# Retuned per-unit cut tables that interleave gram, pick and MLP work on the tensor and scalar queues in steady-state and final tiles

A Trainium2 kernel in raw Bass, reviewed for correctness before it was run.

## The reference

~~~python
import numpy as np
import jax
import jax.numpy as jnp
def _softmax(x, axis=-1):
    return jax.nn.softmax(x, axis=axis)
def _gelu(x):
    return jax.nn.gelu(x, approximate=True)
def _silu(x):
    return jax.nn.silu(x)
def _sigmoid(x):
    return jax.nn.sigmoid(x)
def _layernorm(x, axis=-1, eps=1e-05):
    m = jnp.mean(x, axis=axis, keepdims=True)
    v = jnp.var(x, axis=axis, keepdims=True)
    return (x - m) / jnp.sqrt(v + eps)
def _scatter_add(tgt, idx, src, axis=0):
    return tgt.at[idx].add(src)
def _segment_sum(src, seg, n):
    return jax.ops.segment_sum(src, seg, n)
kernel_name = 'mk_dlrm_tower_d1_rec_r8_109305'
def setup_inputs(seed: int=0):
    np.random.seed(seed)
    _w = jnp.asarray
    def _rec_inputs():
        import jax
        import jax.numpy as jnp
        _tk = jax.random.key(seed)
        ids = jnp.stack([jax.random.randint(jax.random.fold_in(_tk, 200 + f), (2048,), 0, v, jnp.int32) for f, v in enumerate([1250, 1250, 12500, 12500, 12500, 12500, 1250, 1250, 1000, 1000, 1000, 125000, 1250, 1000, 1250, 1250, 12500, 12500, 1250, 1000, 12500, 1000, 12500, 1250, 1250, 1250])], axis=1)
        tbl_0 = 0.05 * jax.random.normal(jax.random.fold_in(_tk, 500 + 0), (1250, 128), jnp.float32)
        tbl_1 = 0.05 * jax.random.normal(jax.random.fold_in(_tk, 500 + 1), (1250, 128), jnp.float32)
        tbl_2 = 0.05 * jax.random.normal(jax.random.fold_in(_tk, 500 + 2), (12500, 128), jnp.float32)
        tbl_3 = 0.05 * jax.random.normal(jax.random.fold_in(_tk, 500 + 3), (12500, 128), jnp.float32)
        tbl_4 = 0.05 * jax.random.normal(jax.random.fold_in(_tk, 500 + 4), (12500, 128), jnp.float32)
        tbl_5 = 0.05 * jax.random.normal(jax.random.fold_in(_tk, 500 + 5), (12500, 128), jnp.float32)
        tbl_6 = 0.05 * jax.random.normal(jax.random.fold_in(_tk, 500 + 6), (1250, 128), jnp.float32)
        tbl_7 = 0.05 * jax.random.normal(jax.random.fold_in(_tk, 500 + 7), (1250, 128), jnp.float32)
        tbl_8 = 0.05 * jax.random.normal(jax.random.fold_in(_tk, 500 + 8), (1000, 128), jnp.float32)
        tbl_9 = 0.05 * jax.random.normal(jax.random.fold_in(_tk, 500 + 9), (1000, 128), jnp.float32)
        tbl_10 = 0.05 * jax.random.normal(jax.random.fold_in(_tk, 500 + 10), (1000, 128), jnp.float32)
        tbl_11 = 0.05 * jax.random.normal(jax.random.fold_in(_tk, 500 + 11), (125000, 128), jnp.float32)
        tbl_12 = 0.05 * jax.random.normal(jax.random.fold_in(_tk, 500 + 12), (1250, 128), jnp.float32)
        tbl_13 = 0.05 * jax.random.normal(jax.random.fold_in(_tk, 500 + 13), (1000, 128), jnp.float32)
        tbl_14 = 0.05 * jax.random.normal(jax.random.fold_in(_tk, 500 + 14), (1250, 128), jnp.float32)
        tbl_15 = 0.05 * jax.random.normal(jax.random.fold_in(_tk, 500 + 15), (1250, 128), jnp.float32)
        tbl_16 = 0.05 * jax.random.normal(jax.random.fold_in(_tk, 500 + 16), (12500, 128), jnp.float32)
        tbl_17 = 0.05 * jax.random.normal(jax.random.fold_in(_tk, 500 + 17), (12500, 128), jnp.float32)
        tbl_18 = 0.05 * jax.random.normal(jax.random.fold_in(_tk, 500 + 18), (1250, 128), jnp.float32)
        tbl_19 = 0.05 * jax.random.normal(jax.random.fold_in(_tk, 500 + 19), (1000, 128), jnp.float32)
        tbl_20 = 0.05 * jax.random.normal(jax.random.fold_in(_tk, 500 + 20), (12500, 128), jnp.float32)
        tbl_21 = 0.05 * jax.random.normal(jax.random.fold_in(_tk, 500 + 21), (1000, 128), jnp.float32)
        tbl_22 = 0.05 * jax.random.normal(jax.random.fold_in(_tk, 500 + 22), (12500, 128), jnp.float32)
        tbl_23 = 0.05 * jax.random.normal(jax.random.fold_in(_tk, 500 + 23), (1250, 128), jnp.float32)
        tbl_24 = 0.05 * jax.random.normal(jax.random.fold_in(_tk, 500 + 24), (1250, 128), jnp.float32)
        tbl_25 = 0.05 * jax.random.normal(jax.random.fold_in(_tk, 500 + 25), (1250, 128), jnp.float32)
        _rk = jax.random.fold_in(_tk, 7)
        r_dense_features = -0.000520686 + 1.00062 * jax.random.normal(jax.random.fold_in(_rk, 101), (2048, 128), jnp.float32)
        W_top1 = 0.0405887 * jax.random.normal(jax.random.fold_in(_tk, 801), (607, 512), jnp.float32)
        W_top2 = 0.0441942 * jax.random.normal(jax.random.fold_in(_tk, 802), (512, 256), jnp.float32)
        W_top3 = 0.0625 * jax.random.normal(jax.random.fold_in(_tk, 803), (256, 1), jnp.float32)
        b_top1 = jnp.zeros((512,), jnp.float32)
        b_top2 = jnp.zeros((256,), jnp.float32)
        return (r_dense_features, ids, tbl_0, tbl_1, tbl_2, tbl_3, tbl_4, tbl_5, tbl_6, tbl_7, tbl_8, tbl_9, tbl_10, tbl_11, tbl_12, tbl_13, tbl_14, tbl_15, tbl_16, tbl_17, tbl_18, tbl_19, tbl_20, tbl_21, tbl_22, tbl_23, tbl_24, tbl_25, W_top1, b_top1, W_top2, b_top2, W_top3)
    r_dense_features, ids, tbl_0, tbl_1, tbl_2, tbl_3, tbl_4, tbl_5, tbl_6, tbl_7, tbl_8, tbl_9, tbl_10, tbl_11, tbl_12, tbl_13, tbl_14, tbl_15, tbl_16, tbl_17, tbl_18, tbl_19, tbl_20, tbl_21, tbl_22, tbl_23, tbl_24, tbl_25, W_top1, b_top1, W_top2, b_top2, W_top3 = _rec_inputs()
    def _L0_rec_setup():
        import jax, jax.numpy as jnp
        import numpy as np
        F = 26
        B, D = (2048, 128)
        _IU0, _IU1 = np.triu_indices(F + 1, k=1)
        _IU0 = jnp.asarray(_IU0)
        _IU1 = jnp.asarray(_IU1)
        key = jax.random.key(seed)
        k1, k2 = jax.random.split(key)
        dense_features = jax.random.normal(k1, (B, D), dtype=jnp.float32)
        sparse_features = jax.random.normal(k2, (B, F, D), dtype=jnp.float32)
        return {'dense_features': dense_features, 'sparse_features': sparse_features}
    _L0_rec_all = _L0_rec_setup()
    _L0_rec_in = {k: v for k, v in _L0_rec_all.items() if k in ()}
    del _L0_rec_all
    return {'r_dense_features': r_dense_features, 'ids': ids, 'tbl_0': tbl_0, 'tbl_1': tbl_1, 'tbl_2': tbl_2, 'tbl_3': tbl_3, 'tbl_4': tbl_4, 'tbl_5': tbl_5, 'tbl_6': tbl_6, 'tbl_7': tbl_7, 'tbl_8': tbl_8, 'tbl_9': tbl_9, 'tbl_10': tbl_10, 'tbl_11': tbl_11, 'tbl_12': tbl_12, 'tbl_13': tbl_13, 'tbl_14': tbl_14, 'tbl_15': tbl_15, 'tbl_16': tbl_16, 'tbl_17': tbl_17, 'tbl_18': tbl_18, 'tbl_19': tbl_19, 'tbl_20': tbl_20, 'tbl_21': tbl_21, 'tbl_22': tbl_22, 'tbl_23': tbl_23, 'tbl_24': tbl_24, 'tbl_25': tbl_25, 'W_top1': W_top1, 'b_top1': b_top1, 'W_top2': W_top2, 'b_top2': b_top2, 'W_top3': W_top3}
def reference(r_dense_features, ids, tbl_0, tbl_1, tbl_2, tbl_3, tbl_4, tbl_5, tbl_6, tbl_7, tbl_8, tbl_9, tbl_10, tbl_11, tbl_12, tbl_13, tbl_14, tbl_15, tbl_16, tbl_17, tbl_18, tbl_19, tbl_20, tbl_21, tbl_22, tbl_23, tbl_24, tbl_25, W_top1, b_top1, W_top2, b_top2, W_top3):
    import jax
    import jax.numpy as jnp
    def _L0_rec_ref(dense_features, sparse_features):
        import jax, jax.numpy as jnp
        import numpy as np
        F = 26
        B, D = (2048, 128)
        _IU0, _IU1 = np.triu_indices(F + 1, k=1)
        _IU0 = jnp.asarray(_IU0)
        _IU1 = jnp.asarray(_IU1)
        combined = jnp.concatenate([dense_features[:, None, :], sparse_features], axis=1)
        interactions = jnp.einsum('bfd,bgd->bfg', combined, combined)
        interactions_flat = interactions[:, _IU0, _IU1]
        return jnp.concatenate([dense_features, interactions_flat], axis=1)
    e = jnp.stack([tbl_0[ids[:, 0]], tbl_1[ids[:, 1]], tbl_2[ids[:, 2]], tbl_3[ids[:, 3]], tbl_4[ids[:, 4]], tbl_5[ids[:, 5]], tbl_6[ids[:, 6]], tbl_7[ids[:, 7]], tbl_8[ids[:, 8]], tbl_9[ids[:, 9]], tbl_10[ids[:, 10]], tbl_11[ids[:, 11]], tbl_12[ids[:, 12]], tbl_13[ids[:, 13]], tbl_14[ids[:, 14]], tbl_15[ids[:, 15]], tbl_16[ids[:, 16]], tbl_17[ids[:, 17]], tbl_18[ids[:, 18]], tbl_19[ids[:, 19]], tbl_20[ids[:, 20]], tbl_21[ids[:, 21]], tbl_22[ids[:, 22]], tbl_23[ids[:, 23]], tbl_24[ids[:, 24]], tbl_25[ids[:, 25]]], axis=1)
    z = _L0_rec_ref(r_dense_features, e)
    z = z.reshape(z.shape[0], -1)
    h = jnp.concatenate([z, r_dense_features], axis=1)
    h = jnp.maximum(h @ W_top1 + b_top1, 0.0)
    h = jnp.maximum(h @ W_top2 + b_top2, 0.0)
    y = h @ W_top3
    return y
_drawn_inputs = setup_inputs
def setup_inputs(seed=0):
    import zlib
    import numpy as np
    out = dict(_drawn_inputs(seed))
    spreads = {'b_top1': (0.0, 0.1), 'b_top2': (0.0, 0.1)}
    factors = {}
    for name, (base, spread) in spreads.items():
        noise = np.random.default_rng([zlib.crc32(name.encode()), seed]).standard_normal(out[name].shape)
        drawn = base * np.exp(spread * noise) if base else spread * noise
        out[name] = jnp.asarray(drawn.astype(out[name].dtype))
    for name, factor in factors.items():
        out[name] = (out[name] * factor).astype(out[name].dtype)
    return out
~~~

## The kernel before

This version passed the check below.

~~~python
import numpy as np
import concourse.bass as bass
from concourse import mybir
from contextlib import ExitStack
F32 = mybir.dt.float32
F32R = mybir.dt.float32r
I32 = mybir.dt.int32
ACT = mybir.ActivationFunctionType
ALU = mybir.AluOpType
BATCH, DIM, TABLES = 2048, 128, 26
FEATURES = TABLES + 1
HID1, HID2 = 512, 256
PAIRS = FEATURES * (FEATURES - 1) // 2
P = 128
TILE, CHUNK_TILES, LAP_TILES = P, 2, 4
TILES = BATCH // TILE
CHUNK = TILE * CHUNK_TILES
CHUNKS = BATCH // CHUNK
LAPS = TILES // LAP_TILES
MEMBERS, GROUPS = 4, TILE // 4
CHUNK_GROUPS = GROUPS * CHUNK_TILES
GROUP_COLS = MEMBERS * FEATURES
BATCH_GROUPS = 4
GRAM_BATCHES = GROUPS // BATCH_GROUPS
PART_ROWS = 125
TURNS = [([8, 9], 8), ([10, 13], 8), ([19, 21], 8), ([0], 10)]
PICKED = [f for of_turn, _ in TURNS for f in of_turn]
PARTS_OF = {f: parts for of_turn, parts in TURNS for f in of_turn}
GATHERED = [f for f in range(TABLES) if f not in PICKED]
PLACE = {f: 1 + n for n, f in enumerate(GATHERED + PICKED)}
UNIT = 4
UNITS = [GATHERED[n:n + UNIT] for n in range(0, len(GATHERED), UNIT)]
NU = len(UNITS)
NT = len(TURNS)
MOST = max(len(of_turn) for of_turn, _ in TURNS)
PICK_ITEMS = [(turn, part) for turn, (_, parts) in enumerate(TURNS) for part in range(parts)]
PICKS = len(PICK_ITEMS)
PICK_END = [sum(parts for _, parts in TURNS[:turn + 1]) for turn in range(NT)]
PART_KINDS = sorted(set(PARTS_OF.values()))
RING = 3
PART_AT = {f: sum(PARTS_OF[g] for g in PICKED[:n]) for n, f in enumerate(PICKED)}
ALL_PARTS = sum(PARTS_OF[f] for f in PICKED)
SHIFTS = (FEATURES - 1) // 2
PAIR_TILES = 3
PAIR_F = FEATURES // PAIR_TILES
PAIR_ROWS = SHIFTS * PAIR_F
WRAP_F = FEATURES - SHIFTS
H1_TILES, H2_TILES = HID1 // P, HID2 // P
ACCS = H1_TILES + H2_TILES + 1
LAST_K = [PAIR_TILES] * H1_TILES + [H1_TILES - 1] * H2_TILES + [H2_TILES - 1]
MLP_ITEMS = [(acc, k) for acc in range(ACCS) for k in range(LAST_K[acc] + 1)]
FIRST_CUTS = dict(pick=[0, 7, 14, 21, 28, PICKS])
SECOND_CUTS = dict(gram=[0, 4, 8, 8, 8, GRAM_BATCHES], pick=[0, 4, 11, 18, 26, PICKS])
ODD_CUTS = dict(gram=[0, 1, 2, 4, 6, GRAM_BATCHES], pick=[0, 7, 14, 21, 28, PICKS])
EVEN_CUTS = dict(gram=[0, 3, 6, 8, 8, GRAM_BATCHES], mlp=[0, 4, 8, 12, 19, len(MLP_ITEMS)])
LAST_CUTS = dict(gram=[0, 2, 4, 6, 8, GRAM_BATCHES], mlp=[0, 0, 4, 11, 18, len(MLP_ITEMS)])
def merge(*lists):
    keyed = [((n + 0.5) / len(x), i, v) for i, x in enumerate(lists) for n, v in enumerate(x)]
    return [v for _, _, v in sorted(keyed, key=lambda k: k[:2])]
def events(t, j, u):
    cuts = (FIRST_CUTS if t == 0 else SECOND_CUTS if t == 1 else LAST_CUTS if t == TILES - 1
            else ODD_CUTS if j % 2 else EVEN_CUTS)
    items = dict(gram=range(GRAM_BATCHES), pick=range(PICKS), mlp=MLP_ITEMS)
    return [("unit", u)] + merge(*([(kind, n) for n in items[kind][at[u]:at[u + 1]]] for kind, at in cuts.items()))
def steps(emit, lap, tiles):
    for j in tiles:
        t = LAP_TILES * lap + j if isinstance(lap, int) else None
        for u in range(NU):
            for kind, which in events(t, j, u):
                if kind != "mlp" or t != 2:
                    emit(kind, which, lap, j)
def gram_tile(lap, j):
    return (lap, j - 1) if j else (lap - 1, LAP_TILES - 1)
def mlp_chunk(lap, j):
    return 2 * lap + (j + 1) // 2 - 2
def pick_chunk(lap, j):
    return 2 * lap + (j + 1) // 2, (j + 1) // 2 % 2
def build(nc, ids, picked_ids, x_t, tables, w_pairs, w_dense_a, w_dense_b, b1, w2, b2, w3, eye, row_of, out):
    ids_t = ids.rearrange("(t p) f -> t p f", p=P)
    picked_ids_c = picked_ids.rearrange("n (c m) -> c n m", m=CHUNK)
    x_tiles = x_t.rearrange("d (t p) -> t d p", p=TILE)
    x_chunks = x_t.rearrange("d (c n) -> c d n", n=CHUNK)
    out_v = out.rearrange("(c j s q) o -> c o s j q", j=CHUNK_TILES, s=MEMBERS, q=GROUPS)
    scratch = nc.dram_tensor("gram_scratch", [2, FEATURES + SHIFTS, FEATURES, MEMBERS, CHUNK_GROUPS], F32).ap()
    with ExitStack() as ctx:
        def sb(name, shape, dt=F32):
            return ctx.enter_context(nc.sbuf_tensor(name, shape, dt))
        def pb(name):
            return ctx.enter_context(nc.psum_tensor(name, [P, 512], F32))
        def sem(name):
            return ctx.enter_context(nc.semaphore(name))
        index = sb("index", [P, LAP_TILES, TABLES], I32)
        rows = sb("rows", [P, 2, len(GATHERED), DIM])
        x_tile = sb("x_tile", [P, 2, TILE])
        emb = sb("emb", [P, LAP_TILES, GROUPS, MEMBERS, FEATURES])
        halves = sb("halves", [PART_ROWS, 2, ALL_PARTS * DIM], F32R)
        row_sb = sb("row_sb", [PART_ROWS, len(PART_KINDS), max(PART_KINDS)])
        picked_ids_sb = sb("picked_ids_sb", [PART_ROWS, len(PICKED), CHUNK], I32)
        one_hot = sb("one_hot", [PART_ROWS, RING, MOST * CHUNK], F32R)
        gram = sb("gram", [GROUP_COLS, GROUP_COLS, CHUNK_GROUPS])
        pairs = sb("pairs", [PAIR_ROWS, PAIR_TILES, MEMBERS, CHUNK_GROUPS])
        x_mlp = sb("x_mlp", [P, CHUNK])
        pair_halves = sb("pair_halves", [PAIR_ROWS, 2, PAIR_TILES, CHUNK], F32R)
        wp_halves = sb("wp_halves", [PAIR_ROWS, 2, PAIR_TILES, HID1], F32R)
        wx_sb = sb("wx_sb", [P, HID1])
        w2_sb = sb("w2_sb", [P, H1_TILES, HID2])
        w3_sb = sb("w3_sb", [P, H2_TILES])
        b1_sb = sb("b1_sb", [P, H1_TILES])
        b2_sb = sb("b2_sb", [P, H2_TILES])
        eye_sb = sb("eye_sb", [P, P])
        h1 = sb("h1", [P, H1_TILES, CHUNK])
        h2 = sb("h2", [P, H2_TILES, CHUNK])
        y_row = h2[0:1, 0, :]
        spare = emb[:, 1:4].rearrange("p j q s f -> p (j q s f)")
        raw_tables = [spare[0:PART_ROWS, PART_AT[f] * DIM:(PART_AT[f] + PARTS_OF[f]) * DIM] for f in PICKED]
        wxb_sb = spare[:, ALL_PARTS * DIM:ALL_PARTS * DIM + HID1]
        wp_at = ALL_PARTS * DIM + HID1
        wp_sb = spare[0:PAIR_ROWS, wp_at:wp_at + PAIR_TILES * HID1].rearrange("r (k n) -> r k n", k=PAIR_TILES)
        unit_ps = [pb(f"unit_ps{i}") for i in range(2)]
        gram_ps = [pb(f"gram_ps{i}") for i in range(2)]
        mlp_ps = [pb(f"mlp_ps{i}") for i in range(2)]
        turn_ps = [pb(f"turn_ps{i}") for i in range(2)]
        index_in = [sem(f"index_in{i}") for i in range(LAP_TILES)]
        x_in = [sem(f"x_in{i}") for i in range(2)]
        picked_in = [sem(f"picked_in{i}") for i in range(NT)]
        gathered = [[sem(f"gathered{i}_{u}") for u in range(NU)] for i in range(2)]
        table_in = [sem(f"table_in{n}") for n in range(len(PICKED))]
        high_split, low_split = sem("high_split"), sem("low_split")
        weights_in, row_in, eye_in = sem("weights_in"), sem("row_in"), sem("eye_in")
        dense_summed = sem("dense_summed")
        x_placed = sem("x_placed")
        unit_ready, unit_taken = sem("unit_ready"), sem("unit_taken")
        one_hot_ready, one_hot_used, turn_taken = sem("one_hot_ready"), sem("one_hot_used"), sem("turn_taken")
        gram_ready, gram_taken = sem("gram_ready"), sem("gram_taken")
        scratch_out = sem("scratch_out")
        x_mlp_in, pairs_in = sem("x_mlp_in"), [sem(f"pairs_in{k}") for k in range(PAIR_TILES)]
        wp_split, pairs_high_split, pairs_split = sem("wp_split"), sem("pairs_high_split"), sem("pairs_split")
        mlp_ready = sem("mlp_ready")
        h1_taken, h2_taken, y_taken, y_out = sem("h1_taken"), sem("h2_taken"), sem("y_taken"), sem("y_out")
        gram_left = sem("gram_left")
        units_opened, loads_opened = sem("units_opened"), sem("loads_opened")
        WEIGHT_DMAS, SCRATCH_DMAS = 7, 2 * MEMBERS
        def emb_place(j, place, n):
            return emb[:, j, :, :, place:place + n].rearrange("d q s f -> d f s q")
        def number(lap, j):
            return LAP_TILES * lap + j
        def table_half(half, n):
            at = PART_AT[PICKED[n]] * DIM
            return halves[:, half, at:at + PARTS_OF[PICKED[n]] * DIM]
        def early(lap, j, tiles):
            return isinstance(lap, int) and number(lap, j) < tiles
        block = ctx.enter_context(nc.Block())
        @block.sync
        def _(sp):
            def load_index(lap, j):
                t = number(lap, j)
                if not early(lap, j, LAP_TILES):
                    sp.wait_ge(unit_ready, NU * (t - LAP_TILES + 1))
                    sp.sem_inc(loads_opened, 1)
                sp.dma_start(index[:, j, :], ids_t[t]).then_inc(index_in[j], 16)
            def load_x(lap, j):
                t = number(lap, j)
                if not early(lap, j, 2):
                    sp.wait_ge(x_placed, t - 1)
                    sp.sem_inc(loads_opened, 1)
                sp.dma_start(x_tile[:, j % 2, :], x_tiles[t]).then_inc(x_in[j % 2], 16)
            def load_picked_ids(c):
                if not (isinstance(c, int) and c == 0):
                    sp.wait_ge(one_hot_ready, PICKS * c)
                    sp.sem_inc(loads_opened, 1)
                for turn, (of_turn, _) in enumerate(TURNS):
                    n0 = PICKED.index(of_turn[0])
                    n1 = n0 + len(of_turn)
                    sp.dma_start(picked_ids_sb[:, n0:n1, :], picked_ids_c[c][n0:n1].unsqueeze(0).broadcast_to(
                        [PART_ROWS, n1 - n0, CHUNK])).then_inc(picked_in[turn], 16)
            def bounce(c, i):
                sp.wait_ge(gram_taken, GRAM_BATCHES * CHUNK_TILES * (c + 1))
                sp.sem_inc(loads_opened, 1)
                for s in range(MEMBERS):
                    r = FEATURES * s
                    own = gram[r:r + FEATURES, r:r + FEATURES, :]
                    wrapped = gram[r:r + SHIFTS, r + WRAP_F:r + FEATURES, :]
                    sp.dma_start(scratch[i, 0:FEATURES, :, s, :], own).then_inc(scratch_out, 16)
                    sp.dma_start(scratch[i, FEATURES:FEATURES + SHIFTS, WRAP_F:, s, :],
                                 wrapped).then_inc(scratch_out, 16)
                sp.wait_ge(h1_taken, H1_TILES * c + 1)
                sp.sem_inc(loads_opened, 1)
                sp.dma_start(x_mlp[:, :], x_chunks[c]).then_inc(x_mlp_in, 16)
                sp.wait_ge(scratch_out, 16 * SCRATCH_DMAS * (c + 1))
                sp.sem_inc(gram_left, 1)
                row = FEATURES * MEMBERS * CHUNK_GROUPS
                for k in range(PAIR_TILES):
                    first = scratch[i, 1 + PAIR_F * k, PAIR_F * k, 0, :]
                    src = bass.AP(tensor=first.tensor, offset=first.offset,
                                  ap=[[row, SHIFTS], [row + MEMBERS * CHUNK_GROUPS, PAIR_F],
                                      [1, MEMBERS * CHUNK_GROUPS]])
                    sp.dma_start(pairs[:, k].rearrange("r s g -> r (s g)"), src).then_inc(pairs_in[k], 16)
                for k in range(PAIR_TILES):
                    sp.wait_ge(pairs_in[k], 16 * (c + 1))
                sp.sem_inc(loads_opened, 1)
            load_index(0, 0)
            load_x(0, 0)
            load_picked_ids(0)
            for n, f in enumerate(PICKED):
                sp.dma_start(raw_tables[n], tables[f].rearrange("(p r) d -> p (r d)", r=PARTS_OF[f])
                             ).then_inc(table_in[n], 16)
                if n == 0:
                    sp.dma_start(eye_sb[:, :], eye).then_inc(eye_in, 16)
                    load_index(0, 1)
                    load_x(0, 1)
            load_index(0, 2)
            load_index(0, 3)
            load_picked_ids(1)
            load_x(0, 2)
            load_x(0, 3)
            with sp.Fori(1, LAPS) as lap:
                load_index(lap, 0)
                load_index(lap, 1)
                load_picked_ids(2 * lap)
                bounce(2 * lap - 2, 0)
                load_x(lap, 0)
                load_x(lap, 1)
                load_index(lap, 2)
                load_index(lap, 3)
                load_picked_ids(2 * lap + 1)
                bounce(2 * lap - 1, 1)
                load_x(lap, 2)
                load_x(lap, 3)
            bounce(CHUNKS - 2, 0)
            bounce(CHUNKS - 1, 1)
        @block.gpsimd
        def _(pool):
            def gather_tile(lap, j):
                i = j % 2
                pool.wait_ge(index_in[j], 16 * (lap + 1))
                pool.sem_inc(units_opened, 1)
                for u, unit in enumerate(UNITS):
                    if not early(lap, j, 2):
                        pool.wait_ge(unit_ready, NU * (number(lap, j) - 2) + u + 1)
                        pool.sem_inc(units_opened, 1)
                    for f in unit:
                        nc.gpsimd.indirect_dma_start(
                            out=rows[:, i, PLACE[f] - 1, :], out_offset=None, in_=tables[f],
                            in_offset=bass.IndirectOffsetOnAxis(ap=index[:, j, f:f + 1], axis=0),
                        ).then_inc(gathered[i][u], 16)
            for j in range(LAP_TILES):
                gather_tile(0, j)
            with pool.Fori(1, LAPS) as lap:
                for j in range(LAP_TILES):
                    gather_tile(lap, j)
        def mlp_operands(acc, k):
            if acc < H1_TILES:
                m = slice(acc * P, (acc + 1) * P)
                if k == 0:
                    return [(wx_sb[:, m], x_mlp[:, :].rearrange("d (j s q) -> d s j q", j=CHUNK_TILES, s=MEMBERS))]
                w_high, w_low = wp_halves[:, 0, k - 1, m], wp_halves[:, 1, k - 1, m]
                high, low = pair_halves[:, 0, k - 1, :], pair_halves[:, 1, k - 1, :]
                return [(w_high, high), (w_high, low), (w_low, high)]
            if acc < H1_TILES + H2_TILES:
                m = acc - H1_TILES
                return [(w2_sb[:, k, m * P:(m + 1) * P], h1[:, k, :])]
            return [(w3_sb[:, k:k + 1], h2[:, k, :])]
        @block.tensor
        def _(pe):
            def unit(lap, j, u):
                i, n = j % 2, NU * number(lap, j) + u
                pe.wait_ge(gathered[i][u], 16 * len(UNITS[u]) * (2 * lap + j // 2 + 1))
                if not (isinstance(lap, int) and n < 2):
                    pe.wait_ge(unit_taken, n - 1)
                for a, f in enumerate(UNITS[u]):
                    last = nc.tensor.transpose(unit_ps[(j + u) % 2][:, a * TILE:(a + 1) * TILE],
                                               rows[:, i, PLACE[f] - 1, :], eye_sb[:, :])
                last.then_inc(unit_ready, 1)
            def gram_batch(lap, j, b):
                if b == 0:
                    pe.wait_ge(unit_taken, NU * (number(lap, j) + 1))
                    pe.wait_ge(x_placed, number(lap, j) + 1)
                    pe.wait_ge(turn_taken, NT * (2 * lap + j // 2 + 1))
                n = GRAM_BATCHES * number(lap, j) + b
                if not (isinstance(lap, int) and n < 2):
                    pe.wait_ge(gram_taken, n - 1)
                for a in range(BATCH_GROUPS):
                    q = b * BATCH_GROUPS + a
                    group = emb[:, j, q, :, :].rearrange("d s f -> d (s f)")
                    last = nc.tensor.matmul(gram_ps[b % 2][0:GROUP_COLS, a * GROUP_COLS:(a + 1) * GROUP_COLS],
                                            group, group, start=True, stop=True)
                last.then_inc(gram_ready, 1)
            def pick(c, n):
                turn, part = PICK_ITEMS[n]
                of_turn, parts = TURNS[turn]
                if part == 0:
                    if isinstance(c, int) and c == 0:
                        pe.wait_ge(low_split, PICKED.index(of_turn[-1]) + 1)
                    if not (isinstance(c, int) and NT * c + turn < 2):
                        pe.wait_ge(turn_taken, NT * c + turn - 1)
                pe.wait_ge(one_hot_ready, PICKS * c + n + 1)
                for a, f in enumerate(of_turn):
                    at = (PART_AT[f] + part) * DIM
                    for half in range(2):
                        last = nc.tensor.matmul(
                            turn_ps[turn % 2][:, a * CHUNK:(a + 1) * CHUNK], halves[:, half, at:at + DIM],
                            one_hot[:, n % RING, a * CHUNK:(a + 1) * CHUNK],
                            start=(part == 0 and a == 0 and half == 0),
                            stop=(part == parts - 1 and a == len(of_turn) - 1 and half == 1),
                            skip_group_check=True)
                last.then_inc(one_hot_used, 1)
            def mlp_item(c, acc, k):
                if acc == 0 and k == 0:
                    pe.wait_ge(x_mlp_in, 16 * (c + 1))
                    pe.wait_ge(y_taken, c + 1)
                if acc == 0 and k > 0:
                    pe.wait_ge(pairs_split, PAIR_TILES * c + k)
                if acc == 1 and k == 0:
                    pe.wait_ge(h2_taken, H2_TILES * c + 1)
                if 2 <= acc < H1_TILES and k == 0:
                    pe.wait_ge(h1_taken, H1_TILES * c + acc)
                if acc == H1_TILES and k == 0:
                    pe.wait_ge(h1_taken, H1_TILES * (c + 1) + 1)
                if acc == ACCS - 1 and k == 0:
                    pe.wait_ge(h2_taken, H2_TILES * (c + 1) + 1)
                o = mlp_ps[acc % 2][0:(1 if acc == ACCS - 1 else P), 0:CHUNK]
                products = mlp_operands(acc, k)
                for n, (lhs, rhs) in enumerate(products):
                    last = nc.tensor.matmul(o, lhs, rhs, start=(k == 0 and n == 0),
                                            stop=(k == LAST_K[acc] and n == len(products) - 1))
                if k == LAST_K[acc]:
                    last.then_inc(mlp_ready, 1)
            def emit(kind, which, lap, j):
                if kind == "unit":
                    unit(lap, j, which)
                elif kind == "gram":
                    gram_batch(*gram_tile(lap, j), which)
                elif kind == "pick":
                    pick(pick_chunk(lap, j)[0], which)
                else:
                    mlp_item(mlp_chunk(lap, j), *which)
            pe.sem_inc(gram_ready, 1)
            pe.wait_ge(eye_in, 16)
            steps(emit, 0, range(3))
            pe.wait_ge(weights_in, 16 * WEIGHT_DMAS)
            pe.wait_ge(dense_summed, 1)
            pe.wait_ge(wp_split, 2)
            with pe.Fori(1, LAPS) as lap:
                steps(emit, lap - 1, [3])
                steps(emit, lap, range(3))
            steps(emit, LAPS - 1, [3])
            for b in range(GRAM_BATCHES):
                gram_batch(LAPS - 1, LAP_TILES - 1, b)
            for acc, k in MLP_ITEMS:
                mlp_item(CHUNKS - 1, acc, k)
        @block.scalar
        def _(act):
            for started, n in ((h1_taken, 1), (h2_taken, 1), (y_taken, 1), (y_out, 16)):
                act.sem_inc(started, n)
            act.dma_start(row_sb[:], row_of).then_inc(row_in, 16)
            def place_x(lap, j):
                t = number(lap, j)
                if not early(lap, j, 3):
                    act.wait_ge(gram_ready, GRAM_BATCHES * (t - 3) + 1)
                act.wait_ge(x_in[j % 2], 16 * (2 * lap + j // 2 + 1))
                nc.scalar.copy(emb_place(j, 0, 1)[:, 0],
                               x_tile[:, j % 2, :].rearrange("d (s q) -> d s q", s=MEMBERS)).then_inc(x_placed, 1)
            def take_unit(lap, j, u):
                act.wait_ge(unit_ready, NU * number(lap, j) + u + 1)
                n = len(UNITS[u])
                src = unit_ps[(j + u) % 2][:, 0:n * TILE].rearrange("d (f s q) -> d f s q", f=n, s=MEMBERS)
                nc.scalar.copy(emb_place(j, PLACE[UNITS[u][0]], n), src).then_inc(unit_taken, 1)
            def take_batch(lap, j, b):
                if b == 0 and j % 2 == 0 and not early(lap, j, 2):
                    act.wait_ge(gram_left, 2 * lap + j // 2)
                act.wait_ge(gram_ready, GRAM_BATCHES * number(lap, j) + b + 2)
                g0 = (j % 2) * GROUPS + b * BATCH_GROUPS
                src = gram_ps[b % 2][0:GROUP_COLS, 0:BATCH_GROUPS * GROUP_COLS].rearrange(
                    "r (q n) -> r n q", q=BATCH_GROUPS)
                nc.scalar.copy(gram[:, :, g0:g0 + BATCH_GROUPS], src).then_inc(gram_taken, 1)
            def take_turn(c, i, turn):
                of_turn, _ = TURNS[turn]
                act.wait_ge(one_hot_used, PICKS * c + PICK_END[turn])
                if isinstance(c, int) and c == 0 and turn == 0:
                    act.wait_ge(low_split, len(PICKED))
                if isinstance(c, int) and c == 1 and turn == 0:
                    act.wait_ge(dense_summed, 1)
                    act.wait_ge(wp_split, 2)
                if not (isinstance(c, int) and c < 2):
                    act.wait_ge(gram_ready, GRAM_BATCHES * CHUNK_TILES * (c - 1) + 1)
                for a in range(CHUNK_TILES):
                    src = turn_ps[turn % 2][:, 0:len(of_turn) * CHUNK].rearrange(
                        "d (f j s q) -> d f j s q", f=len(of_turn), j=CHUNK_TILES, s=MEMBERS)[:, :, a]
                    last = nc.scalar.copy(emb_place(CHUNK_TILES * i + a, PLACE[of_turn[0]], len(of_turn)), src)
                last.then_inc(turn_taken, 1)
            def take_acc(c, acc):
                act.wait_ge(mlp_ready, ACCS * c + acc + 1)
                if acc < H1_TILES:
                    nc.scalar.activation(h1[:, acc, :], mlp_ps[acc % 2][:, 0:CHUNK], ACT.Relu,
                                         bias=b1_sb[:, acc:acc + 1]).then_inc(h1_taken, 1)
                elif acc < ACCS - 1:
                    m = acc - H1_TILES
                    if m == 0:
                        act.wait_ge(y_out, 16 * (c + 1))
                    nc.scalar.activation(h2[:, m, :], mlp_ps[acc % 2][:, 0:CHUNK], ACT.Relu,
                                         bias=b2_sb[:, m:m + 1]).then_inc(h2_taken, 1)
                else:
                    nc.scalar.copy(y_row, mlp_ps[acc % 2][0:1, 0:CHUNK]).then_inc(y_taken, 1)
                    act.wait_ge(y_taken, c + 2)
                    act.dma_start(out_v[c], y_row.rearrange("o (s j q) -> o s j q", s=MEMBERS,
                                                                  j=CHUNK_TILES)).then_inc(y_out, 16)
            def emit(kind, which, lap, j):
                if kind == "unit":
                    if which == 0:
                        place_x(lap, j)
                    take_unit(lap, j, which)
                elif kind == "gram":
                    take_batch(*gram_tile(lap, j), which)
                elif kind == "pick" and which + 1 in PICK_END:
                    take_turn(*pick_chunk(lap, j), PICK_END.index(which + 1))
                elif kind == "mlp" and which[1] == LAST_K[which[0]]:
                    take_acc(mlp_chunk(lap, j), which[0])
            for n in range(len(PICKED)):
                act.wait_ge(table_in[n], 16)
                nc.scalar.copy(table_half(0, n), raw_tables[n]).then_inc(high_split, 1)
            for dst, src in ((wp_sb, w_pairs), (wx_sb[:], w_dense_a), (wxb_sb, w_dense_b), (w2_sb[:], w2),
                             (w3_sb[:], w3), (b1_sb[:], b1), (b2_sb[:], b2)):
                act.dma_start(dst, src).then_inc(weights_in, 16)
            steps(emit, 0, range(3))
            act.wait_ge(weights_in, 16 * WEIGHT_DMAS)
            with act.Fori(1, LAPS) as lap:
                steps(emit, lap - 1, [3])
                steps(emit, lap, range(3))
            steps(emit, LAPS - 1, [3])
            for b in range(GRAM_BATCHES):
                take_batch(LAPS - 1, LAP_TILES - 1, b)
            for acc in range(ACCS):
                take_acc(CHUNKS - 1, acc)
            act.wait_ge(y_out, 16 * (CHUNKS + 1))
        @block.vector
        def _(dve):
            def build_one_hots(c, picks=range(PICKS)):
                for n in picks:
                    turn, part = PICK_ITEMS[n]
                    of_turn, parts = TURNS[turn]
                    if part == 0:
                        dve.wait_ge(picked_in[turn], 16 * (c + 1))
                    if n >= RING:
                        dve.wait_ge(one_hot_used, PICKS * c + n + 1 - RING)
                    elif not (isinstance(c, int) and c == 0):
                        dve.wait_ge(one_hot_used, PICKS * (c - 1) + max(range(n, PICKS, RING)) + 1)
                    n0 = PICKED.index(of_turn[0])
                    n1 = n0 + len(of_turn)
                    kind = PART_KINDS.index(parts)
                    nc.vector.tensor_scalar(
                        one_hot[:, n % RING, 0:(n1 - n0) * CHUNK],
                        picked_ids_sb[:, n0:n1, :].rearrange("p a m -> p (a m)"),
                        row_sb[:, kind, part:part + 1], None, ALU.is_equal).then_inc(one_hot_ready, 1)
            def split_tables(start, end):
                for n in range(start, end):
                    dve.wait_ge(high_split, n + 1)
                    nc.vector.tensor_tensor(table_half(1, n), raw_tables[n], table_half(0, n).bitcast(F32),
                                            ALU.subtract).then_inc(low_split, 1)
            def split_pairs(c):
                dve.wait_ge(h1_taken, H1_TILES * c + 1)
                for k in range(PAIR_TILES):
                    whole = pairs[:, k].rearrange("r s g -> r (s g)")
                    dve.wait_ge(pairs_in[k], 16 * (c + 1))
                    nc.vector.tensor_copy(pair_halves[:, 0, k, :], whole).then_inc(pairs_high_split, 1)
                    dve.wait_ge(pairs_high_split, PAIR_TILES * c + k + 1)
                    nc.vector.tensor_tensor(pair_halves[:, 1, k, :], whole, pair_halves[:, 0, k, :].bitcast(F32),
                                            ALU.subtract).then_inc(pairs_split, 1)
            dve.wait_ge(row_in, 16)
            build_one_hots(0, range(RING))
            split_tables(0, 2)
            build_one_hots(0, range(RING, PICK_END[0]))
            split_tables(2, 4)
            build_one_hots(0, range(PICK_END[0], PICK_END[1]))
            split_tables(4, len(PICKED))
            build_one_hots(0, range(PICK_END[1], PICKS))
            dve.wait_ge(weights_in, 16 * WEIGHT_DMAS)
            nc.vector.tensor_tensor(wx_sb[:, :], wx_sb[:, :], wxb_sb, ALU.add).then_inc(dense_summed, 1)
            nc.vector.tensor_copy(wp_halves[:, 0], wp_sb).then_inc(wp_split, 1)
            dve.wait_ge(wp_split, 1)
            nc.vector.tensor_tensor(wp_halves[:, 1], wp_sb, wp_halves[:, 0].bitcast(F32),
                                    ALU.subtract).then_inc(wp_split, 1)
            build_one_hots(1)
            with dve.Fori(2, CHUNKS) as c:
                build_one_hots(c)
                split_pairs(c - 2)
            split_pairs(CHUNKS - 2)
            split_pairs(CHUNKS - 1)
def pair_rows():
    feature_at = [0] + [1 + f for f in GATHERED + PICKED]
    index = {}
    for i in range(FEATURES):
        for j in range(i + 1, FEATURES):
            index[i, j] = len(index)
    found = np.zeros((PAIR_ROWS, PAIR_TILES), np.int64)
    for k in range(PAIR_TILES):
        for d in range(SHIFTS):
            for n in range(PAIR_F):
                f = PAIR_F * k + n
                a, b = feature_at[f], feature_at[(f + d + 1) % FEATURES]
                found[d * PAIR_F + n, k] = index[min(a, b), max(a, b)]
    return found
def kernel(**inputs):
    import concourse.bacc as bacc
    from concourse.bass_utils import run_bass_kernel_spmd
    a = {k: np.ascontiguousarray(v) for k, v in inputs.items()}
    w1 = a["W_top1"]
    row_of = np.zeros((PART_ROWS, len(PART_KINDS), max(PART_KINDS)), np.float32)
    for kind, parts in enumerate(PART_KINDS):
        row_of[:, kind, :parts] = np.arange(PART_ROWS * parts).reshape(PART_ROWS, parts)
    arrays = {
        "ids": a["ids"],
        "picked_ids": np.ascontiguousarray(a["ids"][:, PICKED].T),
        "x_t": np.ascontiguousarray(a["r_dense_features"].T),
        "w_pairs": np.ascontiguousarray(w1[DIM:DIM + PAIRS][pair_rows()]),
        "w_dense_a": np.ascontiguousarray(w1[:DIM]),
        "w_dense_b": np.ascontiguousarray(w1[DIM + PAIRS:]),
        "b1": np.ascontiguousarray(a["b_top1"].reshape(H1_TILES, P).T),
        "w2": np.ascontiguousarray(a["W_top2"].reshape(H1_TILES, P, HID2).transpose(1, 0, 2)),
        "b2": np.ascontiguousarray(a["b_top2"].reshape(H2_TILES, P).T),
        "w3": np.ascontiguousarray(a["W_top3"].reshape(H2_TILES, P).T),
        "eye": np.eye(P, dtype=np.float32),
        "row_of": row_of,
    }
    for f in range(TABLES):
        arrays[f"tbl_{f}"] = a[f"tbl_{f}"]
    nc = bacc.Bacc("TRN2", target_bir_lowering=False, num_devices=1)
    ap = {k: nc.dram_tensor(k, v.shape, mybir.dt.from_np(v.dtype), kind="ExternalInput").ap()
          for k, v in arrays.items()}
    out = nc.dram_tensor("y", (BATCH, 1), F32, kind="ExternalOutput").ap()
    build(nc, ap["ids"], ap["picked_ids"], ap["x_t"], [ap[f"tbl_{f}"] for f in range(TABLES)], ap["w_pairs"], ap["w_dense_a"],
          ap["w_dense_b"], ap["b1"], ap["w2"], ap["b2"], ap["w3"], ap["eye"], ap["row_of"], out)
    r = run_bass_kernel_spmd(nc, [arrays], core_ids=[0])
    return r.results[0]["y"]
~~~

## The change

The change spreads the work of a tile more evenly over its five transpose units. In odd tiles the gram batches start later and picks lean slightly toward the end. In even tiles the gram batches are thinned over all five units beside the MLP products instead of being packed into the first three. The last tile's gram batches are thinned the same way; the work, buffers and semaphores stay as they were.

~~~diff
--- before.py
+++ after.py
@@ -50,11 +50,11 @@
 LAST_K = [PAIR_TILES] * H1_TILES + [H1_TILES - 1] * H2_TILES + [H2_TILES - 1]
 MLP_ITEMS = [(acc, k) for acc in range(ACCS) for k in range(LAST_K[acc] + 1)]
 FIRST_CUTS = dict(pick=[0, 7, 14, 21, 28, PICKS])
 SECOND_CUTS = dict(gram=[0, 4, 8, 8, 8, GRAM_BATCHES], pick=[0, 4, 11, 18, 26, PICKS])
-ODD_CUTS = dict(gram=[0, 1, 2, 4, 6, GRAM_BATCHES], pick=[0, 7, 14, 21, 28, PICKS])
-EVEN_CUTS = dict(gram=[0, 3, 6, 8, 8, GRAM_BATCHES], mlp=[0, 4, 8, 12, 19, len(MLP_ITEMS)])
-LAST_CUTS = dict(gram=[0, 2, 4, 6, 8, GRAM_BATCHES], mlp=[0, 0, 4, 11, 18, len(MLP_ITEMS)])
+ODD_CUTS = dict(gram=[0, 0, 1, 3, 5, 8], pick=[0, 6, 13, 20, 27, PICKS])
+EVEN_CUTS = dict(gram=[0, 2, 4, 6, 7, 8], mlp=[0, 4, 8, 13, 19, 26])
+LAST_CUTS = dict(gram=[0, 2, 4, 5, 7, 8], mlp=[0, 0, 4, 11, 18, 26])
 def merge(*lists):
     keyed = [((n + 0.5) / len(x), i, v) for i, x in enumerate(lists) for n, v in enumerate(x)]
     return [v for _, _, v in sorted(keyed, key=lambda k: k[:2])]
 def events(t, j, u):
~~~

## The check

The check is the build for the chip, then a run in the instruction-level simulator with its race detector on. The run must end, and the outputs must be finite and agree with the reference within bounds. The ways it can end:

A. it passes
B. a data race: two accesses to the same memory (SBUF, PSUM or DRAM) that nothing orders, a PSUM bank conflict among them
C. a semaphore race: a wait that different increments can meet, or an increment or clear that is not ordered with a wait and can change what the wait sees
D. deadlock or hang: instructions wait on each other for ever, whether the build finds the cycle, the simulator stops, or the run times out
E. NaN or inf turns up in an output or on the way
F. wrong values: finite, but they differ from the reference by more than the check allows
G. a read of memory that was never written or still holds another tile's data, or an access out of bounds
H. the build refuses the kernel: no space, an operand or instruction that the hardware rules do not allow, or a check of the builder such as low-precision accumulation
I. the chip stops the program with an error

## The review, before the run

Only three cut tables move, so the question is whether any ordering or count depended on the old positions inside a tile.

**Coverage.** The derived sizes are `GRAM_BATCHES` = 8, `PICKS` = 8+8+8+10 = 34 and `len(MLP_ITEMS)` = 4·4+2·4+2 = 26. Every new list has six entries, never decreases, starts at 0 and ends at 8, 34 or 26. The literals 8 and 26 equal the names they replace. Empty slices (odd gram in unit 0, last-tile MLP in unit 0) give `merge` an empty list, which it handles. No item is dropped, doubled or reordered within its kind.

**Agreement of the queues.** Tensor and scalar both go through `steps` and `events`, so they see one order. The vector, sync and gpsimd programs never read the cuts. Counts per tile are unchanged, so every wait formula still matches.

**Tensor against scalar.** Each scalar wait is met by the tensor part of its own event or an earlier one. Each tensor wait needs an earlier scalar event:
- `pe.wait_ge(unit_taken, n - 1)` and `pe.wait_ge(gram_taken, n - 1)` need the item two back.
- Picks need the turn two back.
- acc 2 needs acc 0 taken. Item 16 needs item 15, and item 24 needs item 23.

With every list complete, one shared linear order leaves no cycle between these two queues alone, wherever the cuts fall.

**The gram buffer, least trusted.** `gram` is single. Tile 2c, batch 0, waits `act.wait_ge(gram_left, 2 * lap + j // 2)`, which is c. Even tiles now finish their gram in unit 4 instead of unit 2, so `bounce(c-1)` starts later, while odd tiles refill from unit 1 instead of unit 0.
- Take c = 2. `bounce(1)` needs `gram_taken` ≥ 32, reached at the end of tile 4.
- It also needs `h1_taken` ≥ 5. That is the initial 1 plus the four of chunk 0, whose MLP runs in tile 4.
- Earlier sync work needs at most `unit_ready` ≥ 20, `x_placed` ≥ 4 and `one_hot_ready` ≥ 102, all met by tile 3.
- Nothing needs tile 5, where the scalar queue waits. This can stall but cannot lock.

The last tile is alike. `gram_left` ≥ 7 needs `bounce(6)`, which needs gram of tile 13 and h1 of chunk 5, both from tile 14.

**Vector queue.** `build_one_hots(c)` follows `split_pairs(c-3)`, whose inputs come from tile 2c-4, while its picks run in tile 2c-1. `split_pairs(c-2)` needs tile 2c-2 and serves the MLP of tile 2c.

**Reuse, each closed by a semaphore rather than by position:**
- `emb`: `place_x` waits `gram_ready` ≥ 8(t-3)+1, so the gram of tile t-4 is done. `take_turn` waits 16(c-1)+1, covering tiles through 2c-3.
- The gram reads of `emb` wait on `unit_taken`, `x_placed` and `turn_taken`.
- The initial tables and weights inside `emb` are guarded by `low_split`, `dense_summed` and `wp_split`. The first two cut tables are untouched.
- `gram_ps`, `unit_ps` and `turn_ps`: two banks each, freed by the taken counts. `mlp_ps` bank 0 passes from acc 6 to acc 0 by `y_taken`; bank 1 passes from acc 5 to acc 1 by `h2_taken`.
- `x_mlp`, `pairs` and `pair_halves`: freed by `h1_taken` ≥ 4c+1, which implies `pairs_split` of chunk c-1 and all its h1 products.
- `h2` and `y_row`: `y_out`.
- `scratch`: two slots, with `pairs_in` awaited at the end of each bounce.
- `rows`, `index`, `x_tile`, `picked_ids_sb` and `one_hot`: waits outside the cuts.

**Semaphores.** Producers and thresholds are unchanged. `gram_left` cannot run ahead of the scalar wait, since its next increment needs gram batches taken after that wait.

**PSUM accumulation.** The gram, pick and MLP groups that the cuts interleave sit in different banks from one another. The PSUM page of the Trainium skill says a first matmul clears written bits only in its own bank and quadrants, so moving gram among MLP items does not disturb a partial sum.

**Numerics and build.** Operands and per-group accumulation order are identical. Allocation and instruction kinds are identical too.

**Tile 2.** It uses the even table with MLP skipped; its gram list is complete.

Chances: A 95, B 1.5, C 0.5, D 1.5, E 0.2, F 0.5, G 0.3, H 0.4, I 0.1.

Forecast: A

## The result

The version passed the check.

## An earlier try

An earlier version of this change deadlocked:

~~~text
DeadlockException: Deadlock detected!
simulate(): machine quiescent with 44 timeline(s) still parked — deadlock:
  core 0 I-2667: parked on DeviceAcquire { device: Engine { engine: PE, component: WAIT_STAGE }, role: OTHER, parts: DeviceParts { mask: 65535, mode: 0 } }
  core 0 I-2667: parked on SemWait { wait: SyncWait { sync_type: semaphore, id: 152, ant_name: Some("y_taken"), wait_mode: sem_ge_imm, wait_value: Some(8), wait_reg: None }, receive_overhead_ns: 29 }
  core 0 I-2669: parked on DeviceAcquire { device: Engine { engine: PE, component: WAIT_STAGE }, role: OTHER, parts: DeviceParts { mask: 65535, mode: 0 } }
  core 0 I-2670: parked on DeviceAcquire { device: Engine { engine: PE, component: WAIT_STAGE }, role: OTHER, parts: DeviceParts { mask: 65535, mode: 0 } }
  core 0 I-2671: parked on DeviceAcquire { device: Engine { engine: PE, component: WAIT_STAGE }, role: OTHER, parts: DeviceParts { mask: 65535, mode: 0 } }
  core 0 I-2673: parked on DeviceAcquire { device: Engine { engine: PE, component: WAIT_STAGE }, role: OTHER, parts: DeviceParts { mask: 65535, mode: 0 } }
[cut]
~~~

From that version to this one:

~~~diff
--- before.py
+++ after.py
@@ -51,9 +51,9 @@
 MLP_ITEMS = [(acc, k) for acc in range(ACCS) for k in range(LAST_K[acc] + 1)]
 FIRST_CUTS = dict(pick=[0, 7, 14, 21, 28, PICKS])
 SECOND_CUTS = dict(gram=[0, 4, 8, 8, 8, GRAM_BATCHES], pick=[0, 4, 11, 18, 26, PICKS])
-ODD_CUTS = dict(gram=[0, 0, 0, 2, 5, 8], pick=[0, 6, 13, 20, 27, PICKS])
-EVEN_CUTS = dict(gram=[0, 1, 3, 4, 6, 8], mlp=[0, 5, 10, 15, 20, 26])
-LAST_CUTS = dict(gram=[0, 0, 2, 4, 6, 8], mlp=[0, 0, 0, 4, 11, 18])
+ODD_CUTS = dict(gram=[0, 0, 1, 3, 5, 8], pick=[0, 6, 13, 20, 27, PICKS])
+EVEN_CUTS = dict(gram=[0, 2, 4, 6, 7, 8], mlp=[0, 4, 8, 13, 19, 26])
+LAST_CUTS = dict(gram=[0, 2, 4, 5, 7, 8], mlp=[0, 0, 4, 11, 18, 26])
 def merge(*lists):
     keyed = [((n + 0.5) / len(x), i, v) for i, x in enumerate(lists) for n, v in enumerate(x)]
     return [v for _, _, v in sorted(keyed, key=lambda k: k[:2])]
~~~

## Why

**List ends.** The rest of the schedule assumes that every cut list covers its items exactly once. Tensor and scalar replay one order from `events`, and all waits use absolute numbers such as `ACCS * c + acc + 1`, so a missing item that carries an increment leaves a permanent shortfall. Here all six lists run from 0 to 8, 34 (`PICKS`) or 26.

The earlier try decides this point. Its last-tile list was `mlp=[0, 0, 0, 4, 11, 18]`. The first 16 items are accs 0 to 3, items 16 to 19 are acc 4, 20 to 23 are acc 5, and 24 and 25 are acc 6. Stopping at 18 leaves acc 4 unfinished and drops accs 5 and 6.

The last tile has lap 3 and j 3, so `mlp_chunk` gives 6+2-2 = chunk 6. `y_taken` begins at 1 and chunks 0 to 5 bring it to 7.

In code order, the tensor queue next does the remaining gram batches and then `mlp_item(CHUNKS - 1, acc, k)`. Its first item needs `pe.wait_ge(y_taken, c + 1)` = 8, which is the printed wait on `y_taken` with value 8. The scalar queue skipped the same items. It then does its remaining gram batches and reaches `take_acc(CHUNKS - 1, acc)`, whose first wait is `mlp_ready` ≥ 50. The tensor queue has given 42+4 = 46.

So the tensor queue waits for an increment that the scalar queue can only make after products standing behind that very wait. The scalar queue's own park falls outside the printed lines and is counted from the code.

The present list ends at 26. Chunk 6 then raises `y_taken` to 8 before the tail.

**The single gram buffer.** Even tiles now finish their gram batches in the last unit, so the bounce starts later. `act.wait_ge(gram_left, 2 * lap + j // 2)` stops the refill until the scratch writes have completed, because `sp.sem_inc(gram_left, 1)` follows `sp.wait_ge(scratch_out, 16 * SCRATCH_DMAS * (c + 1))`. For tile 4 the value is 2. That needs 32 batches and the h1 results of chunk 0, all from tile 4 or earlier, while the scalar queue waits in tile 5.

**emb.** Later gram batches read `emb` later. The rewriting copies are held by counts of `gram_ready`, as in `act.wait_ge(gram_ready, GRAM_BATCHES * (t - 3) + 1)`, not by position.

**Shared order.** A wait such as `gram_taken, n - 1` needs an event earlier in the common list, so a full set of cuts puts no cycle through it between the tensor and scalar queues.

**A similar slip, not run.** An odd gram list ending at 7 would drop one batch in tile 3. In tile 4 the scalar queue would want `gram_ready` 26 and find 25, while the tensor queue's second batch would want `gram_taken` 24 and find 23.

**Not settled.** The earlier try also had other inner cuts. They let the tensor queue reach the tail, but that run says nothing of its outputs. No run isolates the list end, and no timing is shown, so the intended gain in balance is unproved.

## On a chip

The simulator pass leaves open how long the queues stall on a chip with the new cuts, since no timing is shown. The PSUM page of the Trainium skill says that two engines in one bank and quadrant at once raise an error on the chip; the code keeps the tensor writes and scalar reads of each bank apart by the ready and taken semaphores, which the change does not touch.

## The review in hindsight

The review was right, and its first check was the deciding one: each new list "starts at 0 and ends at 8, 34 or 26". The earlier try broke exactly that property, with a list ending at 18.

Its trace of tile 4 and the last tile also showed that later gram batches can delay the refill of `gram` but not lock it.

It named the gram buffer as least trusted. The earlier deadlock came from a list end instead, and the review did not work out what a short list would do to `y_taken` and `mlp_ready`. That count would have shown why the replacement of `len(MLP_ITEMS)` by a literal deserved the closer look.

## What to carry to other kernels

When a schedule table is retuned, check first that every list covers its items exactly once, the special list for the final trip included. With waits on absolute counts, an item left out by both queues can still deadlock, because later waits may count its increment; an item without an increment may leave a wrong value instead. A literal in place of a computed length removes the tie to the item list, so compare it with that length by hand. Only then trace whether moved work delays the release of a buffer that the moved work itself needs.
